# A change to a kernel

A Trainium2 kernel in Tile for eight cores. Each change is traced through the code before it is run; then its result is given, and at the end why.

## The inputs

From the reference program:

~~~python
kernel_name = 'mk_xattn_ffn_d1_seqx_r4_e6dd6f'
~~~

The reference program's inputs, by name, type and shape, before any split over the cores:

~~~text
x: bfloat16 [32, 128, 512]
ctx_2048: bfloat16 [32, 128, 512]
mask_Bx1xSxS_fk0: bfloat16 [32, 1, 128, 128]
L0_xattn_Wq: bfloat16 [512, 512]
L0_xattn_Wk: bfloat16 [512, 512]
L0_xattn_Wv: bfloat16 [512, 512]
L0_xattn_Wo: bfloat16 [512, 512]
L0_xattn_gate: bfloat16 [1, 32, 1, 1]
L0_ffn_router_w: bfloat16 [8, 512]
L0_ffn_w1: bfloat16 [8, 704, 512]
L0_ffn_w2: bfloat16 [8, 512, 352]
~~~

## The kernel

This version passes the check below. Parts that the changes do not touch are left out, as marked.

~~~python
import numpy as np
import ml_dtypes
from contextlib import ExitStack
from concourse import mybir
import concourse.bass as bass
from concourse.replica_groups import get_cc_xor_peer_info
BF = mybir.dt.bfloat16
F32 = mybir.dt.float32
F16 = mybir.dt.float16
ACT = mybir.ActivationFunctionType
ALU = mybir.AluOpType
AX = mybir.AxisListType
ENG = mybir.EngineType
ALLE = (ENG.PE, ENG.Activation, ENG.DVE, ENG.Pool, ENG.SP)
# ... lines 15 to 20 stand in the diff
def input_shard_spec():
    return {
        "x": (ALLC, None, None),
# ... lines 24 to 28 left out
def _consts():
# ... lines 30 to 34 left out
    rope = np.stack([cos * 0.25, sin * 0.25, cos, sin], 1).astype(np.float32)
    ident = np.eye(128, dtype=np.float32)
# ... lines 37 to 45 left out
def kernel(tc, ins, outs):
# ... lines 47 to 54 left out
    with ExitStack() as es:
        P1 = es.enter_context(tc.sbuf_pool(name="const", bufs=1))
        W3 = es.enter_context(tc.sbuf_pool(name="work3", bufs=3))
        ea = ExitStack()
        PA = ea.enter_context(tc.sbuf_pool(name="attn", bufs=1))
        WK = ea.enter_context(tc.sbuf_pool(name="work", bufs=2))
        WT = ea.enter_context(tc.sbuf_pool(name="workt", bufs=3))
        ew = ExitStack()
        PSU = es.enter_context(tc.psum_pool(name="psu", bufs=6))
        PSO = es.enter_context(tc.psum_pool(name="pso", bufs=2))
# ... lines 65 to 68 left out
        def pmb():
            return PSU.tile([128, 1024], BF, name="pmb", tag="u")
        xs = PA.tile([128, 4, 512], BF, name="xs")
        cs = PA.tile([128, 4, 512], BF, name="cs")
        wq = PA.tile([128, 4, 512], BF, name="wq")
        wk = PA.tile([128, 4, 512], BF, name="wk")
        wv = PA.tile([128, 4, 512], BF, name="wv")
        wo = PA.tile([128, 4, 512], BF, name="wo")
        ident = P1.tile([128, 128], BF, name="ident")
        gt = PA.tile([128, 32], BF, name="gt")
        rope = PA.tile([128, 4, 16], F32, name="rope")
        ms = PA.tile([128, 4, 128], BF, name="ms")
        PW = ew.enter_context(tc.sbuf_pool(name="wts", bufs=1))
        w1 = PW.tile([128, 6, 512], BF, name="w1")
        w2 = PW.tile([128, 4, 352], BF, name="w2")
# ... lines 84 to 86 left out
        tri, iota, tri8 = cst[:, 0:128], cst[:, 128:256], cst[:, 256:320]
# ... lines 88 to 90 left out
        rw = PW.tile([8, 512], BF, name="rw")
# ... lines 92 to 117 left out
        NB = 3
        QA, KA, AKA, VA, AVA = [], [], [], [], []
# ... lines 120 to 122 left out
        for i in range(NB):
            if i < 2:
                eng = (nc.vector, nc.gpsimd)[i]
# ... lines 126 to 135 left out
            av = PA.tile([128, 32, 17], BF, name=f"ava{i}")
            nc.gpsimd.memset(av[:, :, 16:17], 1.0)
            VA.append(v); AVA.append(av)
        x2 = P1.tile([128, 4, 512], F32, name="x2")
# ... lines 140 to 145 left out
        yd = nc.dram_tensor("yd", [NBLK * 128, 512], BF)
        negM = PA.tile([128, 4], F32, name="negM")
        mk = PA.tile([128, 4], BF, name="mk")
        badall = PA.tile([128, 8, 1], F32, name="badall")
        rcs = PA.tile([128, 4, 4, 2, 8], F32, name="rcs")
# ... lines 151 to 158 stand in the diff
        def stats(mv, i, src):
            st = WK.tile([128, 6], F32, name="st")
            nc.vector.bn_stats(st[:], src)
# ... lines 162 to 190 stand in the diff
            t1 = WK.tile([128, 32, 16], BF, name="t1")
            t2 = WK.tile([128, 32, 16], BF, name="t2")
            for hf in range(2):
                nc.gpsimd.tensor_tensor(
                    t2[:, :, hf * 8 : hf * 8 + 8], qs[:, :, (1 - hf) * 8 : (1 - hf) * 8 + 8],
# ... lines 196 to 384 stand in the diff
            if b >= NT:
                cf = WK.tile([128, 8], F32, name="cf")
                cw = WK.tile([128, 8], BF, name="cw")
                nc.vector.tensor_scalar(cf[:], OH[:, 0, b, :], CW[:, b, 0:1], None, ALU.mult)
                nc.vector.scalar_tensor_tensor(cw[:], OH[:, 1, b, :], CW[:, b, 1:2], cf[:], ALU.mult, ALU.add)
# ... lines 390 to 416 stand in the diff
        def weights():
# ... lines 418 to 424 stand in the diff
                c = 0
                for g in range(2):
# ... lines 427 to 457 stand in the diff
        I32, U32 = mybir.dt.int32, mybir.dt.uint32
        regs = []
# ... lines 460 to 466 stand in the diff
                for u in range(t):
# ... lines 468 to 473 stand in the diff
            nb = PM.tile([128, 1, 8], F32, name="nb", bufs=1)
            nc.vector.tensor_scalar(nb[:, 0, :], tot, 0.5, None, ALU.is_gt)
            g = PM.tile([128, NT, 8], F32, name="g", bufs=1)
            nc.vector.tensor_scalar(g[:], rk, 127.5, None, ALU.is_gt)
            for k in range(1, NT):
                nc.vector.scalar_tensor_tensor(nb[:, 0, :], tot, 128.0 * k + 0.5, nb[:, 0, :], ALU.is_gt, ALU.add)
            bp = PM.tile([128, 2, NT, 8], F32, name="bp", bufs=1)
            for k in range(2, NT):
                nc.vector.scalar_tensor_tensor(g[:], rk, 128.0 * k - 0.5, g[:], ALU.is_gt, ALU.add)
            nc.vector.scalar_tensor_tensor(bp[:, 1, :, :], g[:], -128.0, rk, ALU.mult, ALU.add)
            st8 = PM.tile([128, 8, 8], F32, name="st8", bufs=1)
            nc.vector.tensor_tensor(st8[:], nb[:].broadcast_to([128, 8, 8]), tri8.rearrange("p (a b) -> p a b", a=8), ALU.mult)
# ... lines 486 to 517 stand in the diff
                X[i] = PM.tile([128, 512], BF, name="xr", bufs=4)
            nc.gpsimd.indirect_dma_start(out=X[i][:], out_offset=None, in_=h2d[:, :],
                                         in_offset=bass.IndirectOffsetOnAxis(ap=idx[:, i : i + 1], axis=0))
        def block1(XT, G, i):
            wb = every[:, bass.ds(regs[i], 1), :]
# ... lines 523 to 531 left out
            G[i] = PM.tile([128, 352], BF, name="ga", bufs=3)
            nc.vector.scalar_tensor_tensor(G[i][:], tg[:], 0.5, pu[:, :352], ALU.mult, ALU.mult)
        def gtrans(G, j):
            pt = pmb()
# ... lines 536 to 541 left out
        def block2(gT, j):
# ... lines 543 to 547 left out
            nc.scalar.copy(y[:], p[:])
            nc.sync.dma_start(yd[j * 128 : j * 128 + 128, :], y[:])
        def blocks(i0, i1, depth=4, X=None):
            X, XT, G = {} if X is None else X, {}, {}
            def tx(i):
# ... lines 553 to 565 stand in the diff
                j = i - 2
                if j >= i0:
                    gT = gtrans(G, j)
                if i < i1:
                    block1(XT, G, i)
                if j >= i0:
                    block2(gT, j)
        def loadregs():
            _, regs[:] = nc.values_load_multi_w_load_instructions(
                ei[0:1, 0:NBLK], engines=(ENG.PE,), min_val=0, max_val=7, skip_runtime_bounds_check_because="clamped to 0..7")
        def extra():
            used = nc.values_load(ei[0:1, NBLK : NBLK + 1], engines=ALLE, min_val=0, max_val=NBLK,
# ... lines 578 to 586 stand in the diff
                ys[t, c] = yc = PM.tile([128, 512], BF, name="xr", bufs=4)
                nc.gpsimd.indirect_dma_start(out=yc[:], out_offset=None, in_=yd[:, :],
                                             in_offset=bass.IndirectOffsetOnAxis(ap=SL[:, c, t : t + 1], axis=0))
            def add(t):
                for c in range(2):
                    o = x2[:, t, :] if c == 0 else ov[:, t, :]
                    nc.vector.scalar_tensor_tensor(o, ys[t, c][:], CW[:, t, c : c + 1], x2[:, t, :], ALU.mult, ALU.add)
# ... lines 594 to 615 stand in the diff
                        for k in range(4):
                            nc.tensor.matmul(pg[:n, q * 128 : q * 128 + 128], ew1[:, k, q * 352 + o : q * 352 + o + n], xx[:, k, :],
                                             start=(k == 0), stop=(k == 3), skip_group_check=True)
                    th = W3.tile([128, 128], BF, name="thd")
                    nc.scalar.activation(th[:n, :], pg[:n, 0:128], ACT.Tanh, scale=0.5)
# ... lines 621 to 630 stand in the diff
                    for m, (o, n) in enumerate(MT):
                        nc.tensor.matmul(p[:, :w], acts[:n, e * 3 + m, :], ew2[:n, m, i * w : i * w + w],
# ... lines 633 to 638 stand in the diff
            cT = WK.tile([128, 4, 128], BF, name="cT")
            KT = WT.tile([128, 2, 8, 128], BF, name="KT")
            QT = WK.tile([128, 8, 128], BF, name="QT")
            QT2 = WT.tile([128, 8, 128], BF, name="QT2")
            cb = WK.tile([128, 512], BF, name="h2")
            nc.sync.dma_start(cb[:], ctx[b, :, :])
            transpose4(hT[:], hs[:, b, :], "act")
            transpose4(cT[:], cb, "act")
            for dst, c in ((Q, 0), (K, 2)):
                t1, t2 = rope_mul(proj(hT, wq if c == 0 else wk), c, c + 1)
                nc.vector.tensor_tensor(dst[:, :, 0:16], t1[:], t2[:], ALU.add)
# ... lines 650 to 658 stand in the diff
                    for j in range(4):
                        t = sc()
                        tv = t[:].rearrange("p (a k) -> p a k", a=4)
                        if s == 0:
                            nc.tensor.matmul(tv, ident[:], ms[:, b : b + 1, :].broadcast_to([128, 4, 128]), start=True, stop=False, skip_group_check=True)
# ... lines 664 to 667 left out
            nc.vector.tensor_scalar(m[:], m[:], -1.0, None, ALU.mult)
            pc = WK.tile([128, 2, 32], BF, name="pc")
            for i in range(3):
                nc.vector.tensor_copy(pc[:], m[:])
# ... lines 672 to 678 stand in the diff
                O = Ot[:, :272].rearrange("p (s h d) -> p s h d", s=2, d=17)
                for s in range(2):
                    for k in range(2):
                        j = j2 + k
# ... lines 683 to 686 left out
                        for a in range(4):
                            nc.tensor.matmul(t[:, a * 128 : a * 128 + 128], KT[32 * j : 32 * j + 32, s, g4 + a, :], QT2[32 * j : 32 * j + 32, g4 + a, :],
                                             start=(s == 1), stop=True, skip_group_check=True)
                        pT = W3.tile([128, 4, 128], BF, name="pT", bufs=4)
# ... lines 691 to 697 stand in the diff
                nc.vector.tensor_tensor(o1[:], O[:, :, :, 0:16], rg[:].unsqueeze(3).broadcast_to([128, 2, 8, 16]), ALU.mult)
                ov_ = att4[:, b].rearrange("p (g j d) -> p g j d", j=4, d=16)[:, g4 : g4 + 4, j2 : j2 + 2, :]
                of = o1[:].rearrange("p s (a k) d -> p s a k d", k=2)
# ... lines 701 to 710 stand in the diff
            flags["bi"] = bi = PM.tile([1, 1], I32, name="bi", bufs=1)
            nc.vector.tensor_copy(bi[:], p[0:1, 0:1])
        def fallback():
            flag = nc.values_load(flags["bi"][0:1, 0:1], engines=ALLE, min_val=0, max_val=65535,
                                  skip_runtime_bounds_check_because="a count of at most 8 * 128 * 12 rows")
            with tc.If(flag > 0):
# ... lines 717 to 724 left out
                for b in range(4):
                    drain(tail(b))
                drain(dispatch())
                loadregs()
                drain(blocks(0, NBLK))
                drain(combine(6, again))
                for e in range(0, 8, 4):
# ... lines 732 to 740 stand in the diff
        acts = PM.tile([128, 24, 128], BF, name="acts", bufs=1)
        idx = PM.tile([128, NBLK], U32, name="ix", bufs=1)
        ei = PM.tile([1, NBLK + 1], I32, name="ei", bufs=1)
        SL = PM.tile([128, 2, NT], U32, name="sl", bufs=1)
        X0 = {}
        full = [nc.dram_tensor(f"full{t}", [8, 128, 512], BF)[:, :, :] for t in range(4)]
# ... lines 747 to 763 stand in the diff
    nc = tc.nc
    cols = slice(c0, c0 + w)
    src = ov[:, t, cols]
    for arm in tc.SwitchCoreId([ENG.Pool, ENG.SP], n=128):
        r = arm.logical % 8
        if r != 0:
            pi = get_cc_xor_peer_info(arm.logical, r, node_id_4=arm.node_id_4)
            cc.remote_dma(full[t][r, :, cols], src, remote_sem=cc.sems[ch], pid=pi.peer_pid,
                          routing_id=pi.peer_routing_id, dma_engine_mask=pi.peer_dma_mask)
        else:
            if ch == 1:
                cc.wait_entry_barrier(synchronizes=full)
# ... lines 776 to 779 left out
            cc.wait_inc(cc.sems[ch], total, acquire=[full[t]])
            nc.sync.dma_start(outv[t, 0, :, cols], src)
            nc.sync.dma_start(outv[t, 1:8, :, cols], full[t][1:8, :, cols])
~~~

## The check

Each version is built for the chip and then run in the instruction-level simulator with its race detector on. The run must end, and the outputs must be finite and agree with the reference within bounds. A version can fail by a data race, a semaphore race, a deadlock, NaN or inf, wrong values, a read of memory that it has not written, or a refusal by the build. The simulator fills memory that was never written with NaN and refuses most reads of bytes that still belong to an earlier tile. Tile gives a tile its slot at its first write; tiles of one tag take their slots in the order in which the code first writes them, while other ready work may be reordered; a deadlock over slots is found when the kernel is built. The race detector takes semaphore waits and drains, with what follows from them, as order. Queue order serves between TensorE's matmuls and transposes, except in the row-tile case below; on another engine it does not order a compute instruction's write after an earlier compute instruction's read, whatever the distance. It also counts as data races, when nothing orders them, two engines on one PSUM bank and 32-partition quadrant, reads included; two matmuls from different row tiles of one tiling mode into one bank and quadrant; and two Pool instructions in which different Q7 cores both read or both write the same 16 partitions, the cores being counted from each operand's start partition. A wait on an engine's compute instruction covers its earlier compute instructions. Most reads of SBUF or PSUM bytes last written under another tensor's name are refused, padding included.

## Change 1, to the kernel above

~~~diff
--- before.py
+++ after.py
@@ -15,6 +15,13 @@
 NT = 3
 NBLK, NST = 13, 9
 SUM_HI, SUM_LO = 1e30, 1e-33
+ORDER = (
+    "c0c0c0n0n0c0n1k0c0n1k0m0k0k0q0m0c0k0c1v0k1k1c0q0n2m0q1k0c2c1k0q0c2c0c1w0q1n2n3v0r0v1c1w0v1r0k1q1n3k1k2r0k2w0c1q0r0w0q1q0"
+    "w0w0r0c1r0k1q1c2c2s0k1s0k1k2r1k3a0k2k3s0a0r1c2s0q2w0c2a0a0r1w0k2q2s0r1a0k3k3w0a0r1r1w0s0c1a0q2c1s1a0s1a0c3k2a1c3s0c3k2r2"
+    "r2k3a1w0c3w0s0c2r2c2w0w0r2a0s1a0q2s1w0q3q3a0a1a1q2s1a1r2a1s1r2k3a1s1c3k3c3a1s1q3v2r3v2t0t0a1a1s2r3a1q3s2v3a2v3s2a1r3q3r3"
+    "a2t1t1t0a2s2a2s2t1t0a2s2t1t0a2a2s2r3a2s2c3t1a2a2t1r3c3a2t1a2s3t1t2t2s3t2t1t2t0t0a3s3t0a3t0s3t2a3t1t2t0t2a3s3t2a3t2t2a3d0"
+    "a3s3d0s3a3s3d0a3a3a3d0d0a3d0t2t0t1"
+)
 GROUP = [list(range(8))]
 ALLC = ("core_a", "core_b", "hbm")
 MT = [(0, 128), (128, 128), (256, 96)]
@@ -151,8 +158,8 @@
         fl = PA.tile([128, 4, 2], F32, name="fl")
         bad = PA.tile([128, 1], F32, name="bad")
         def rstd(mv, n):
-            v = WK.tile([128, n], F32, name=f"rv{n}")
-            y = WK.tile([128, n], F32, name=f"ry{n}")
+            v = WK.tile([128, n], F32, name=f"rv{n}", bufs=4)
+            y = WK.tile([128, n], F32, name=f"ry{n}", bufs=4)
             nc.gpsimd.tensor_scalar(v[:], mv[:, :, 1], 1e-5, None, ALU.add)
             nc.gpsimd.tensor_tensor(y[:], v[:], nhalf[:, 0:n], ALU.pow)
             return y
@@ -162,29 +169,30 @@
             nc.vector.bn_aggr(mv[:, i, :], st[:])
         def norm(dst, src, mv, rs, i):
             nc.vector.tensor_scalar(dst, src, mv[:, i, 0:1], rs[:, i : i + 1], ALU.subtract, ALU.mult)
-        def transpose4(dst, src, eng):
-            pt = pmb()
-            for k in range(4):
-                nc.tensor.transpose(pt[:, k * 128 : k * 128 + 128], src[:, k * 128 : k * 128 + 128], ident[:])
-            v = pt[:, :512].rearrange("p (k t) -> p k t", k=4)
+        def copy(dst, v, eng):
             if eng == "act":
                 nc.scalar.copy(dst, v)
             else:
                 nc.vector.tensor_copy(dst, v)
+        def turn4(src):
+            pt = pmb()
+            for k in range(4):
+                nc.tensor.transpose(pt[:, k * 128 : k * 128 + 128], src[:, k * 128 : k * 128 + 128], ident[:])
+            return pt[:, :512].rearrange("p (k t) -> p k t", k=4)
+        def turn8(src):
+            pt = pmb()
+            for g in range(8):
+                nc.tensor.transpose(pt[:, g * 128 : g * 128 + 128], src[:, g * 4 : g * 4 + 4, :].rearrange("p a b -> p (a b)"), ident[:])
+            return pt[:].rearrange("p (g t) -> p g t", t=128)
+        def transpose4(dst, src, eng):
+            copy(dst, turn4(src), eng)
         def proj(xT, w):
             p = pm()
             for k in range(4):
                 nc.tensor.matmul(p[:], xT[:, k, :], w[:, k, :], start=(k == 0), stop=(k == 3))
             return p
-        def transposeG(dst, src, g0, g1, eng):
-            pt = pmb()
-            for g in range(g0, g1):
-                nc.tensor.transpose(pt[:, (g - g0) * 128 : (g - g0) * 128 + 128], src[:, g * 4 : g * 4 + 4, :].rearrange("p a b -> p (a b)"), ident[:])
-            v = pt[:, : (g1 - g0) * 128].rearrange("p (g t) -> p g t", t=128)
-            if eng == "act":
-                nc.scalar.copy(dst, v)
-            else:
-                nc.vector.tensor_copy(dst, v)
+        def transpose8(dst, src, eng):
+            copy(dst, turn8(src), eng)
         def rope_mul(p, c, s):
             qs = WK.tile([128, 32, 16], BF, name="qs")
             nc.scalar.copy(qs[:].rearrange("p h d -> p (h d)"), p[:])
@@ -196,189 +204,183 @@
                     rope[:, s : s + 1, hf * 8 : hf * 8 + 8].broadcast_to([128, 32, 8]), ALU.mult)
             nc.gpsimd.tensor_tensor(t1[:], qs[:], rope[:, c : c + 1, :].broadcast_to([128, 32, 16]), ALU.mult)
             return t1, t2
-        def masks():
-            pt = pmb()
-            for b in range(4):
-                nc.tensor.transpose(pt[:, b * 128 : b * 128 + 128], ms[:, b, :], ident[:])
-            nc.vector.tensor_reduce(mk[:], pt[:, :512].rearrange("p (b q) -> p b q", b=4), AX.X, ALU.max)
-            nc.vector.tensor_reduce(negM[:], ms[:], AX.X, ALU.max)
-            nc.vector.tensor_scalar(negM[:], negM[:], -1.0, None, ALU.mult)
-            mn = WK.tile([128, 4], F32, name="mn")
-            nc.vector.tensor_reduce(mn[:], pt[:, :512].rearrange("p (b q) -> p b q", b=4), AX.X, ALU.min)
-            nc.vector.tensor_tensor(mn[:], mk[:], mn[:], ALU.is_gt)
-            nc.vector.tensor_reduce(bad[:], mn[:], AX.X, ALU.add)
         state = {}
         hs = PA.tile([128, 4, 512], BF, name="hs")
         def ln1(b):
-            yield [f"x{b}"], "D.7 G.7", []
-            mv = WK.tile([128, 1, 2], F32, name="mv1")
+            mv = WK.tile([128, 1, 2], F32, name="mv1", bufs=4)
             stats(mv, 0, xs[:, b, :])
             rs = rstd(mv, 1)
-            yield [], "D.32", [f"hs{b}"]
+            yield
             norm(hs[:, b, :], xs[:, b, :], mv, rs, 0)
-        def front(b):
-            i = b % NB
-            fe, FE = ("act", "A.5") if b < 1 else ("dve", "D.35")
-            f8, F8 = ("act", "A.95") if b < 1 else ("dve", "D.6")
-            yield [f"c{b}", f"fa{b - 2}", f"fb{b - 3}", f"bk{b - 3}"], "P.27 " + FE, []
-            Q, K, AK = QA[b % 2], KA[b % 2], AKA[b % 2]
-            hT = WK.tile([128, 4, 128], BF, name="hT")
-            cT = WK.tile([128, 4, 128], BF, name="cT")
-            KT = WT.tile([128, 2, 8, 128], BF, name="KT")
-            QT = WK.tile([128, 8, 128], BF, name="QT")
-            QT2 = WT.tile([128, 8, 128], BF, name="QT2")
-            state[b] = (KT, QT, QT2)
-            transpose4(cT[:], cs[:, b, :], fe)
-            yield [f"hs{b}"], "P.27 A.48", []
-            transpose4(hT[:], hs[:, b, :], "act")
-            yield ["wk"], "P1.05 A.48", []
-            p = proj(cT, wk)
-            nc.scalar.copy(AK[:, :, 0:16], p[:].rearrange("p (h d) -> p h d", d=16))
-            yield ["wq", "rope"], "P1.05 A.48 G2.4", [f"tq{b}"]
-            p = proj(hT, wq)
-            tq = rope_mul(p, 0, 1)
-            yield [], "P.53 " + F8, [f"kt1{b}"]
-            transposeG(KT[:, 1, :, :], AK, 0, 8, f8)
-            yield [], "P1.05 A.48 G2.4", [f"tk{b}"]
-            p = proj(hT, wk)
-            tk = rope_mul(p, 2, 3)
-            yield ["wv"], "P1.05 A.48", []
-            p = proj(hT, wv)
-            nc.scalar.copy(VA[i][:, :, 0:16], p[:].rearrange("p (h d) -> p h d", d=16))
-            yield [f"tq{b}", f"fb{b - 2}"], "D.34 P.53 D.6", [f"qt{b}"]
-            nc.vector.tensor_tensor(Q[:, :, 0:16], tq[0][:], tq[1][:], ALU.add)
-            transposeG(QT[:], Q, 0, 8, "dve")
-            yield ["wv"], "P1.05 A.48", []
-            p = proj(cT, wv)
-            nc.scalar.copy(AVA[i][:, :, 0:16], p[:].rearrange("p (h d) -> p h d", d=16))
-            yield [f"tk{b}", "mk"], "D.45 P.53 " + F8, [f"fa{b}"]
-            nc.vector.tensor_tensor(K[:, :, 0:16], tk[0][:], tk[1][:], ALU.add)
+        def part(b, k):
+            if (b, k) not in state:
+                state[b, k] = {"KT": lambda: WT.tile([128, 2, 8, 128], BF, name="KT"), "hT": lambda: WK.tile([128, 4, 128], BF, name="hT"),
+                               "cT": lambda: WK.tile([128, 4, 128], BF, name="cT"), "QT": lambda: WK.tile([128, 8, 128], BF, name="QT"),
+                               "QT2": lambda: WT.tile([128, 8, 128], BF, name="QT2")}[k]()
+            return state[b, k]
+        def heads(p):
+            return p[:].rearrange("p (h d) -> p h d", d=16)
+        def front_c(b):
+            fe = "act" if b < 1 else "dve"
+            pt = turn4(cs[:, b, :])
+            yield
+            copy(part(b, "cT")[:], pt, fe)
+            yield
+            p = proj(part(b, "cT"), wk)
+            yield
+            nc.scalar.copy(AKA[b % 2][:, :, 0:16], heads(p))
+            yield
+            pt = turn8(AKA[b % 2])
+            yield
+            copy(part(b, "KT")[:, 1, :, :], pt, fe)
+            yield
+            p = proj(part(b, "cT"), wv)
+            yield
+            nc.scalar.copy(AVA[b % NB][:, :, 0:16], heads(p))
+        def front_q(b):
+            pt = turn4(hs[:, b, :])
+            yield
+            copy(part(b, "hT")[:], pt, "act")
+            yield
+            p = proj(part(b, "hT"), wq)
+            yield
+            t1, t2 = rope_mul(p, 0, 1)
+            yield
+            nc.vector.tensor_tensor(QA[b % 2][:, :, 0:16], t1[:], t2[:], ALU.add)
+            yield
+            pt = turn8(QA[b % 2])
+            yield
+            copy(part(b, "QT")[:], pt, "dve")
+        def front_k(b):
+            K = KA[b % 2]
+            p = proj(part(b, "hT"), wk)
+            yield
+            t1, t2 = rope_mul(p, 2, 3)
+            yield
+            nc.vector.tensor_tensor(K[:, :, 0:16], t1[:], t2[:], ALU.add)
             nc.vector.tensor_copy(K[:, :, 16:17], mk[:, b : b + 1].unsqueeze(2).broadcast_to([128, 32, 1]))
-            transposeG(KT[:, 0, :, :], K, 0, 8, f8)
+            yield
+            pt = turn8(K)
+            yield
+            copy(part(b, "KT")[:, 0, :, :], pt, "act" if b < 1 else "dve")
+        def front_v(b):
+            p = proj(part(b, "hT"), wv)
+            yield
+            nc.scalar.copy(VA[b % NB][:, :, 0:16], heads(p))
         def rowmax(b):
-            yield [f"qt{b}", f"kt1{b}"], "P.35 D1.2", []
-            Q = QA[b % 2]
-            KT, QT, QT2 = state[b]
+            Q, KT, QT = QA[b % 2], part(b, "KT"), part(b, "QT")
             m = WK.tile([128, 8, 4], F32, name="m")
-            def smax(j2):
+            for j2 in (0, 2):
                 ts = [sc(), sc()]
                 for g in range(8):
                     for dj in range(2):
                         j = j2 + dj
                         nc.tensor.matmul(ts[dj][:, g * 64 : g * 64 + 64], QT[32 * j : 32 * j + 16, g, :],
                                          KT[32 * j : 32 * j + 16, 1, g, 0:64], start=True, stop=True, skip_group_check=True)
+                yield
                 for dj in range(2):
                     nc.vector.tensor_reduce(m[:, :, j2 + dj], ts[dj][:].rearrange("p (a k) -> p a k", a=8), AX.X, ALU.max)
-            smax(0)
-            yield [], "P.35 D1.6", [f"m0{b}"]
-            smax(2)
-            nc.vector.tensor_scalar(Q[:, :, 17], m[:].rearrange("p g j -> p (g j)"), -1.0, -60.0, ALU.mult, ALU.add)
-            yield [f"m0{b}"], "P.53 D.6", [f"q0{b}", f"q1{b}", f"fb{b}"]
-            transposeG(QT2[:], Q, 0, 8, "dve")
-        att4 = cs
-        def back(b):
-            yield [f"q0{b}", f"fa{b}", f"bk{b - 1}"], "", []
-            i = b % NB
-            KT, QT, QT2 = state[b]
-            att = att4[:, b]
-            def scores(u, s):
+                if j2:
+                    nc.vector.tensor_scalar(Q[:, :, 17], m[:].rearrange("p g j -> p (g j)"), -1.0, -60.0, ALU.mult, ALU.add)
+                yield
+            pt = turn8(Q)
+            yield
+            copy(part(b, "QT2")[:], pt, "dve")
+        UNITS = [(u, s) for u in range(4) for s in range(2)]
+        probs = {}
+        def scores(b):
+            KT, QT2 = part(b, "KT"), part(b, "QT2")
+            for n, (u, s) in enumerate(UNITS):
                 ts = [sc(), sc()]
-                qq = QT2
                 g4, j2 = (u // 2) * 4, (u % 2) * 2
                 for a in range(4):
                     for k in range(2):
                         j = j2 + k
-                        g = g4 + a
-                        c = a * 128
-                        nc.tensor.matmul(ts[k][:, c : c + 128], KT[32 * j : 32 * j + 32, s, g, :],
-                                         qq[32 * j : 32 * j + 32, g, :], start=True, stop=True, skip_group_check=True)
-                ps = []
+                        nc.tensor.matmul(ts[k][:, a * 128 : a * 128 + 128], KT[32 * j : 32 * j + 32, s, g4 + a, :],
+                                         QT2[32 * j : 32 * j + 32, g4 + a, :], start=True, stop=True, skip_group_check=True)
+                probs[b, n] = []
                 for k in range(2):
                     pT = W3.tile([128, 4, 128], BF, name="pT", bufs=4)
                     nc.scalar.activation(pT[:].rearrange("p a k -> p (a k)"), ts[k][:], ACT.Exp,
                                          bias=(negM[:, b : b + 1] if s == 0 else 0.0))
-                    ps.append(pT)
-                return ps
-            def av(O, u, s, ps):
-                vv = (VA, AVA)[s][i]
+                    probs[b, n].append(pT)
+                yield
+        att4 = cs
+        def attend(b):
+            for n, (u, s) in enumerate(UNITS):
+                vv = (VA, AVA)[s][b % NB]
                 g4, j2 = (u // 2) * 4, (u % 2) * 2
+                if s == 0:
+                    Ot = PSO.tile([128, 512], F32, name="O")
+                    O = Ot[:, :272].rearrange("p (s h d) -> p s h d", s=2, d=17)
                 for k in range(2):
                     for a in range(4):
-                        nc.tensor.matmul(O[:, s, a * 2 + k, :], ps[k][:, a, :], vv[:, (g4 + a) * 4 + j2 + k, :],
+                        nc.tensor.matmul(O[:, s, a * 2 + k, :], probs[b, n][k][:, a, :], vv[:, (g4 + a) * 4 + j2 + k, :],
                                          start=True, stop=True, skip_group_check=True)
-            def finish(O, u):
-                g4, j2 = (u // 2) * 4, (u % 2) * 2
+                yield
+                if s == 0:
+                    continue
                 rc = rcs[:, b, u, :, :]
                 nc.vector.reciprocal(rc, O[:, :, :, 16])
-                rg = WK.tile([128, 2, 8], F32, name="rg")
+                rg = WK.tile([128, 2, 8], F32, name="rg", bufs=4)
                 nc.vector.tensor_tensor(rg[:], rc, gts[:, u], ALU.mult)
                 o1 = WK.tile([128, 2, 8, 16], F32, name="o1")
                 nc.vector.tensor_tensor(o1[:], O[:, :, :, 0:16], rg[:].unsqueeze(3).broadcast_to([128, 2, 8, 16]), ALU.mult)
-                ov_ = att.rearrange("p (g j d) -> p g j d", j=4, d=16)[:, g4 : g4 + 4, j2 : j2 + 2, :]
+                ov_ = att4[:, b].rearrange("p (g j d) -> p g j d", j=4, d=16)[:, g4 : g4 + 4, j2 : j2 + 2, :]
                 of = o1[:].rearrange("p s (a k) d -> p s a k d", k=2)
                 eng = nc.vector if u == 3 else nc.gpsimd
                 eng.tensor_tensor(ov_, of[:, 0], of[:, 1], ALU.add)
-            units = [(u, s) for u in range(4) for s in range(2)]
-            Os, ps = {}, {}
-            for n in range(-1, 8):
-                for k in (0, 1) if n < 0 else (n + 2,):
-                    if k < 8:
-                        u, s = units[k]
-                        yield [f"q{u // 2}{b}", f"fa{b}", f"bk{b - 1}"], "P.27 A.97", [f"p{b}{k}"]
-                        ps[k] = scores(u, s)
-                if n >= 0:
-                    u, s = units[n]
-                    yield [f"p{b}{n}"], "P.24" + (" D.17 D.15 D.4 G.42" if s else ""), [f"o{b}", f"bk{b}"] if n == 7 else []
-                    if s == 0:
-                        Ot = PSO.tile([128, 512], F32, name="O")
-                        Os[u] = Ot[:, :272].rearrange("p (s h d) -> p s h d", s=2, d=17)
-                    av(Os[u], u, s, ps[n])
-                    if s == 1:
-                        finish(Os[u], u)
-            r2 = rcs[:, b].rearrange("p u s h -> p (u s h)")
-            nc.vector.tensor_reduce(fl[:, b, 0:1], r2, AX.X, ALU.max)
-            nc.vector.tensor_reduce(fl[:, b, 1:2], r2, AX.X, ALU.min)
-            nc.vector.scalar_tensor_tensor(bad[:], fl[:, b, 0:1], SUM_HI, bad[:], ALU.is_gt, ALU.add)
-            nc.vector.scalar_tensor_tensor(bad[:], fl[:, b, 1:2], SUM_LO, bad[:], ALU.is_lt, ALU.add)
+                if u == 3:
+                    r2 = rcs[:, b].rearrange("p u s h -> p (u s h)")
+                    nc.vector.tensor_reduce(fl[:, b, 0:1], r2, AX.X, ALU.max)
+                    nc.vector.tensor_reduce(fl[:, b, 1:2], r2, AX.X, ALU.min)
+                    nc.vector.scalar_tensor_tensor(bad[:], fl[:, b, 0:1], SUM_HI, bad[:], ALU.is_gt, ALU.add)
+                    nc.vector.scalar_tensor_tensor(bad[:], fl[:, b, 1:2], SUM_LO, bad[:], ALU.is_lt, ALU.add)
+                yield
         def tail(b):
-            yield [f"o{b}"], "P.27 A.48", []
+            pt = turn4(att4[:, b])
+            yield
             aT = WK.tile([128, 4, 128], BF, name="aT")
-            transpose4(aT[:], att4[:, b], "act")
-            yield ["wo"], "P1.05 D.6 D.75 D.15 G.7", [f"r{b}"]
+            copy(aT[:], pt, "act")
+            yield
             p = proj(aT, wo)
+            yield
             nc.vector.tensor_tensor(x2[:, b, :], p[:], xs[:, b, :], ALU.add)
-            mv = WK.tile([128, 1, 2], F32, name="mv1")
+            mv = WK.tile([128, 1, 2], F32, name="mv1", bufs=4)
             stats(mv, 0, x2[:, b, :])
             rs = rstd(mv, 1)
-            yield [f"r{b}"], "D.46", [f"h{b}"]
+            yield
             h2 = WK.tile([128, 512], BF, name="h2")
             norm(h2[:], x2[:, b, :], mv, rs, 0)
-            yield [f"h{b}"], "P.27 A.48", []
             h2T = h2T3
             if b < NT:
                 nc.sync.dma_start(h2d[b * 128 : b * 128 + 128, :], h2[:])
                 h2T = WK.tile([128, 4, 128], BF, name="h2T")
-            transpose4(h2T[:], h2, "act")
-            yield ["rT"], "P.13 D.2 D.2 D.2 A.2", [f"e{b}"]
+            yield
+            pt = turn4(h2)
+            yield
+            copy(h2T[:], pt, "act")
+            yield
             p = pm()
             for k in range(4):
                 nc.tensor.matmul(p[:, :8], h2T[:, k, :], rT[:, k, :], start=(k == 0), stop=(k == 3))
-            lg = WK.tile([128, 8], F32, name="lg")
+            yield
+            lg = WK.tile([128, 8], F32, name="lg", bufs=4)
             nc.vector.tensor_copy(lg[:], p[:, :8])
-            tp = WK.tile([128, 8], F32, name="tp")
+            tp = WK.tile([128, 8], F32, name="tp", bufs=4)
             nc.vector.max(tp[:], lg[:])
-            mi = WK.tile([128, 8], mybir.dt.uint32, name="mi")
+            dl = WK.tile([128, 1], F32, name="dl", bufs=4)
+            nc.vector.tensor_tensor(dl[:], tp[:, 1:2], tp[:, 0:1], ALU.subtract)
+            mi = WK.tile([128, 8], mybir.dt.uint32, name="mi", bufs=4)
             nc.vector.max_index(mi[:], tp[:], lg[:])
-            mf = WK.tile([128, 2, 1], F32, name="mf")
+            mf = WK.tile([128, 2, 1], F32, name="mf", bufs=4)
             nc.vector.tensor_copy(mf[:, :, 0], mi[:, 0:2])
-            dl = WK.tile([128, 1], F32, name="dl")
-            nc.vector.tensor_tensor(dl[:], tp[:, 1:2], tp[:, 0:1], ALU.subtract)
-            ex = WK.tile([128, 1], F32, name="ex")
+            ex = WK.tile([128, 1], F32, name="ex", bufs=4)
             nc.scalar.activation(ex[:], dl[:], ACT.Exp)
-            yield [f"e{b}"], "D.25 D.2 D.2 D.2", [f"tl{b}"]
+            yield
             nc.vector.tensor_tensor(OH[:, :, b, :], iota[:, 0:8].unsqueeze(1).broadcast_to([128, 2, 8]), mf[:].broadcast_to([128, 2, 8]), ALU.is_equal)
             nc.vector.tensor_tensor(OM[:, b, :], OH[:, 0, b, :], OH[:, 1, b, :], ALU.add)
-            yield [f"e{b}"], "D.25 D.2", [f"tw{b}"]
+            yield
             nc.vector.tensor_scalar(dl[:], ex[:], 1.0, None, ALU.add)
             nc.vector.reciprocal(CW[:, b, 0:1], dl[:])
             nc.vector.tensor_tensor(CW[:, b, 1:2], ex[:], CW[:, b, 0:1], ALU.mult)
@@ -390,27 +392,17 @@
                 pt = pmb()
                 nc.tensor.transpose(pt[:8, :128], cw[:], ident[:])
                 nc.vector.tensor_copy(cwT[:], pt[:8, :128])
-        tok = dict.fromkeys("x0 x1 x2 x3 c0 c1 c2 c3 wk wq wv wo rope w1 w2 ms gt rw ev".split(), 0)
-        for b in range(-4, 0):
-            for n in ("fa", "fb", "bk"):
-                tok[f"{n}{b}"] = 0
-        TAIL = (0.25, 0.33, 0.55, 0.65, 0.75, 0.82, 0.9)
+        def drain(g):
+            for _ in g:
+                pass
         def run(*streams):
-            todo = []
-            for si, (g, n, t0, d) in enumerate(streams):
-                todo += [(t0 + d * f, si) for f in (n if isinstance(n, tuple) else [(k + 0.5) / n for k in range(n)])]
-            todo = [si for _, si in sorted(todo)]
-            head = [next(st[0]) for st in streams]
-            while todo:
-                for k, si in enumerate(todo):
-                    if head[si] is None or all(n in tok for n in head[si][0]):
-                        break
-                todo.pop(k)
-                if head[si] is not None:
-                    for g in head[si][2]:
-                        tok[g] = 0
-                    head[si] = next(streams[si][0], None)
-            assert all(h is None for h in head)
+            todo = sorted((t, i) for i, (_, times) in enumerate(streams) for t in times)
+            for _, i in todo:
+                next(streams[i][0], None)
+            for g, _ in streams:
+                assert next(g, 0) == 0
+        def spread(n, t0, d):
+            return [t0 + d * (k + 0.5) / n for k in range(n)]
         mine = PW.tile([128, 4352], BF, name="mine")
         every = P1.tile([128, 8, 4352], BF, name="every")
         rT = PA.tile([128, 4, 8], BF, name="rT")
@@ -418,7 +410,6 @@
             w1t = mine[:, 0:2816].rearrange("p (k c) -> p k c", k=4)
             w2t = mine[:, 2816:4352].rearrange("p (m c) -> p m c", m=3)
             for k in range(4):
-                yield ["w1"], "P.35 A.65", []
                 if k == 0:
                     nc.gpsimd.memset(w2t[96:128, 2, :], 0.0)
                 pt = pmb()
@@ -427,31 +418,42 @@
                     for m, (o, n) in enumerate(MT):
                         nc.tensor.transpose(pt[:, c : c + n], w1[:n, g * 3 + m, k * 128 : k * 128 + 128], ident[:n, :n])
                         c += n
+                yield
                 nc.scalar.copy(w1t[:, k, :], pt[:, :704])
+                yield
             for m, (o, n) in enumerate(MT):
-                yield ["w2"], "P.27 A.5", []
                 pt = pmb()
                 for a in range(4):
                     nc.tensor.transpose(pt[:n, a * 128 : a * 128 + 128], w2[:, a, o : o + n], ident[:])
+                yield
                 nc.scalar.copy(w2t[:n, m, :], pt[:n, :512])
-            yield [], "", []
+                yield
             with tc.collective(replica_groups=GROUP, shared_outs=[every[:]], sems=1) as cc:
                 (recv,) = cc.sems
                 cc.remote_dma_broadcast_einops(every[:], mine[:], remote_sem=recv, repeat="R p f -> S p R f")
                 cc.wait_inc(recv, 16, acquire=[every[:]])
         def misc():
-            yield ["ms"], "P.27 D.6 D.6 D.1", ["mk"]
-            masks()
-            yield ["gt", "rw"], "A.12", ["rT"]
             pt = pmb()
-            for k in range(4):
-                nc.tensor.transpose(pt[:, k * 8 : k * 8 + 8], rw[:, k * 128 : k * 128 + 128], ident[:8, :8])
-            nc.vector.tensor_copy(rT[:].rearrange("p k e -> p (k e)"), pt[:, :32])
+            for b in range(4):
+                nc.tensor.transpose(pt[:, b * 128 : b * 128 + 128], ms[:, b, :], ident[:])
+            yield
+            nc.vector.tensor_reduce(mk[:], pt[:, :512].rearrange("p (b q) -> p b q", b=4), AX.X, ALU.max)
+            nc.vector.tensor_reduce(negM[:], ms[:], AX.X, ALU.max)
+            nc.vector.tensor_scalar(negM[:], negM[:], -1.0, None, ALU.mult)
+            mn = WK.tile([128, 4], F32, name="mn")
+            nc.vector.tensor_reduce(mn[:], pt[:, :512].rearrange("p (b q) -> p b q", b=4), AX.X, ALU.min)
+            nc.vector.tensor_tensor(mn[:], mk[:], mn[:], ALU.is_gt)
+            nc.vector.tensor_reduce(bad[:], mn[:], AX.X, ALU.add)
+            yield
             nc.gpsimd.memset(gts[:], 1.0)
             for u in range(4):
                 g4, j2 = (u // 2) * 4, (u % 2) * 2
                 nc.scalar.activation(gts[:, u, 1, :].rearrange("p (a k) -> p a k", k=2),
                                      gt[:].rearrange("p (g j) -> p g j", j=4)[:, g4 : g4 + 4, j2 : j2 + 2], ACT.Tanh)
+            pt = pmb()
+            for k in range(4):
+                nc.tensor.transpose(pt[:, k * 8 : k * 8 + 8], rw[:, k * 128 : k * 128 + 128], ident[:8, :8])
+            nc.vector.tensor_copy(rT[:].rearrange("p k e -> p (k e)"), pt[:, :32])
             for t in range(NT):
                 nc.vector.tensor_scalar(tokid[:, t : t + 1], cst[:, 320:321], 128.0 * t, None, ALU.add)
         ov = xs
@@ -460,7 +462,6 @@
         onef = P1.tile([128, 1], F32, name="onef")
         nc.gpsimd.memset(onef[:], 1.0)
         def dispatch():
-            yield [f"tl{t}" for t in range(NT)], "P.2", []
             p = pm()
             for t in range(NT):
                 nc.tensor.matmul(p[:, t * 8 : t * 8 + 8], tri, OM[:, t, :], start=True, stop=(t == 0), skip_group_check=True)
@@ -468,6 +469,7 @@
                     nc.tensor.matmul(p[:, t * 8 : t * 8 + 8], ones[:], OM[:, u, :], start=False, stop=(u == t - 1), skip_group_check=True)
             for t in range(NT):
                 nc.tensor.matmul(p[:, NT * 8 : NT * 8 + 8], ones[:], OM[:, t, :], start=(t == 0), stop=(t == NT - 1), skip_group_check=True)
+            yield
             rt = PM.tile([128, NT * 8 + 8], F32, name="rt", bufs=1)
             nc.vector.tensor_copy(rt[:], p[:, 0 : NT * 8 + 8])
             rk, tot = rt[:, 0 : NT * 8].rearrange("p (t e) -> p t e", t=NT), rt[:, NT * 8 : NT * 8 + 8]
@@ -486,32 +488,35 @@
             st = PM.tile([128, 1, 8], F32, name="st_", bufs=1)
             nc.vector.tensor_reduce(st[:, 0, :], st8[:], AX.X, ALU.add)
             nc.vector.tensor_tensor(bp[:, 0, :, :], g[:], st[:].broadcast_to([128, NT, 8]), ALU.add)
+            yield
+            en = PM.tile([1, 1, 8], F32, name="en", bufs=1)
+            nc.vector.tensor_tensor(en[:, 0, :], st[0:1, 0, :], nb[0:1, 0, :], ALU.add)
+            le = PM.tile([1, NBLK, 8], F32, name="le", bufs=1)
+            nc.vector.tensor_tensor(le[:], en[:].broadcast_to([1, NBLK, 8]), iota[0:1, 0:NBLK].unsqueeze(2).broadcast_to([1, NBLK, 8]), ALU.is_le)
+            eb = PM.tile([1, NBLK], F32, name="eb", bufs=1)
+            nc.vector.tensor_reduce(eb[:], le[:], AX.X, ALU.add)
             pr = PM.tile([128, 2, 2, NT * 8], F32, name="pr", bufs=1)
             for c in range(2):
                 nc.vector.tensor_tensor(pr[:, c], bp[:].rearrange("p b t e -> p b (t e)"),
                                         OH[:, c, 0 : NT, :].rearrange("p t e -> p (t e)").unsqueeze(1).broadcast_to([128, 2, NT * 8]), ALU.mult)
             V = PM.tile([128, 2, 2, NT, 1], F32, name="V", bufs=1)
             nc.vector.tensor_reduce(V[:].rearrange("p c b t o -> p (c b t o)"), pr[:].rearrange("p c b (t e) -> p (c b t) e", e=8), AX.X, ALU.add)
+            yield
+            nc.vector.tensor_scalar(ei[:, 0:NBLK], eb[:], 7.0, None, ALU.min)
+            nc.vector.tensor_copy(ei[:, NBLK : NBLK + 1], en[:, 0, 7:8])
             A = PM.tile([128, 2, NT, 128], F16, name="A", bufs=1)
             B = PM.tile([128, 2, NT, NBLK], F16, name="B", bufs=1)
             for c in range(2):
                 nc.vector.tensor_tensor(A[:, c], iota.unsqueeze(1).broadcast_to([128, NT, 128]), V[:, c, 1].broadcast_to([128, NT, 128]), ALU.is_equal)
                 nc.vector.tensor_tensor(B[:, c], iota[:, 0:NBLK].unsqueeze(1).broadcast_to([128, NT, NBLK]), V[:, c, 0].broadcast_to([128, NT, NBLK]), ALU.is_equal)
                 nc.vector.tensor_tensor(B[:, c], B[:, c], tokid[:].unsqueeze(2).broadcast_to([128, NT, NBLK]), ALU.mult)
-            yield [], "P.3 D.2", ["ds"]
+            yield
             p = pm()
             for c in range(2):
                 for t in range(NT):
                     nc.tensor.matmul(p[:, 0:NBLK], A[:, c, t, :], B[:, c, t, :], start=(c + t == 0), stop=(c + t == NT))
+            yield
             nc.vector.tensor_copy(idx[:], p[:, 0:NBLK])
-            en = PM.tile([1, 1, 8], F32, name="en", bufs=1)
-            nc.vector.tensor_tensor(en[:, 0, :], st[0:1, 0, :], nb[0:1, 0, :], ALU.add)
-            le = PM.tile([1, NBLK, 8], F32, name="le", bufs=1)
-            nc.vector.tensor_tensor(le[:], en[:].broadcast_to([1, NBLK, 8]), iota[0:1, 0:NBLK].unsqueeze(2).broadcast_to([1, NBLK, 8]), ALU.is_le)
-            eb = PM.tile([1, NBLK], F32, name="eb", bufs=1)
-            nc.vector.tensor_reduce(eb[:], le[:], AX.X, ALU.add)
-            nc.vector.tensor_scalar(ei[:, 0:NBLK], eb[:], 7.0, None, ALU.min)
-            nc.vector.tensor_copy(ei[:, NBLK : NBLK + 1], en[:, 0, 7:8])
             nc.vector.scalar_tensor_tensor(SL[:], V[:, :, 0, :, 0], 128.0, V[:, :, 1, :, 0], ALU.mult, ALU.add)
         def gather(X, i):
             if i not in X:
@@ -553,13 +558,12 @@
                 if i < i1:
                     XT[i] = PM.tile([128, 4, 128], BF, name="xT")
                     transpose4(XT[i][:], X[i], "dve")
-            yield ["ix"], "", []
             for i in range(i0, min(i0 + depth, i1)):
                 if i not in X:
                     gather(X, i)
             tx(i0)
             for i in range(i0, i1 + 2):
-                yield [], "", ["y"] if i == i1 + 1 else []
+                yield
                 if i + depth < i1:
                     gather(X, i + depth)
                 tx(i + 1)
@@ -578,9 +582,6 @@
                                   skip_runtime_bounds_check_because="the number of blocks")
             with tc.If(used > NST):
                 drain(blocks(NST, NBLK))
-        def drain(g):
-            for _ in g:
-                pass
         def combine(ch, full):
             ys = {}
             def ga(t, c):
@@ -594,22 +595,21 @@
             def send(t):
                 send_chunk(tc, cc, ch + t, t, 0, 512, full, ov, outv)
             for f, *a in ((ga, 0, 0), (ga, 0, 1), (ga, 1, 0), (ga, 1, 1), (add, 0), (ga, 2, 0), (ga, 2, 1), (send, 0), (add, 1), (send, 1), (add, 2), (send, 2)):
-                yield [], "", []
                 f(*a)
+                yield
         def weighted(e0, e1):
             for e in range(e0, e1):
-                yield ["tw3"], "", []
                 p = pm()
                 nc.tensor.matmul(p[:, :128], sel[:, e, :], cwT[:], start=True, stop=True)
                 cb = W3.tile([128, 1, 128], BF, name="cb")
                 nc.scalar.copy(cb[:, 0, :], p[:, :128])
                 xw[e] = PM.tile([128, 4, 128], BF, name="xw", bufs=5)
                 nc.gpsimd.tensor_tensor(xw[e][:], h2T3[:], cb[:].broadcast_to([128, 4, 128]), ALU.mult)
+                yield
         def dense1(e0, e1):
             for e in range(e0, e1):
                 ew1 = every[:, e, 0:2816].rearrange("p (k c) -> p k c", k=4)
                 for m, (o, n) in enumerate(MT):
-                    yield [], "", ["ac"] if (e, m) == (7, 2) else []
                     pg = pm()
                     for q in range(2):
                         xx = (h2T3[:], xw[e])[q]
@@ -621,10 +621,10 @@
                     tg = W3.tile([128, 128], BF, name="tgd")
                     nc.vector.scalar_tensor_tensor(tg[:n, :], th[:n, :], 1.0, pg[:n, 0:128], ALU.add, ALU.mult)
                     nc.vector.tensor_tensor(acts[:n, e * 3 + m, :], tg[:n, :], pg[:n, 128:256], ALU.mult)
+                    yield
         def dense2(splits, ch, full):
             w = 512 // splits
             for i in range(splits):
-                yield ["ac"], "", []
                 p = PSO.tile([128, 512], F32, name="O")
                 for e in range(8):
                     ew2 = every[:, e, 2816:4352].rearrange("p (m c) -> p m c", m=3)
@@ -633,6 +633,7 @@
                                          start=(e == 0 and m == 0), stop=(e == 7 and m == 2))
                 nc.vector.tensor_tensor(ov[:, 3, i * w : i * w + w], p[:, :w], x2[:, 3, i * w : i * w + w], ALU.add)
                 send_chunk(tc, cc, ch + 3 + i, 3, i * w, w, full, ov, outv)
+                yield
         def exact(b):
             Q, K, AK, V, AV = QA[0], KA[0], AKA[0], VA[0], AVA[0]
             hT = WK.tile([128, 4, 128], BF, name="hT")
@@ -650,9 +651,9 @@
             for dst, xT, w in ((AK, cT, wk), (V, hT, wv), (AV, cT, wv)):
                 p = proj(xT, w)
                 nc.scalar.copy(dst[:, :, 0:16], p[:].rearrange("p (h d) -> p h d", d=16))
-            transposeG(KT[:, 0, :, :], K, 0, 8, "dve")
-            transposeG(KT[:, 1, :, :], AK, 0, 8, "dve")
-            transposeG(QT[:], Q, 0, 8, "dve")
+            transpose8(KT[:, 0, :, :], K, "dve")
+            transpose8(KT[:, 1, :, :], AK, "dve")
+            transpose8(QT[:], Q, "dve")
             m = WK.tile([128, 2, 32], F32, name="mx")
             for s in range(2):
                 for g4 in range(0, 8, 4):
@@ -672,7 +673,7 @@
                 nc.vector.tensor_tensor(m[:], m[:], pc[:], ALU.subtract)
                 for s in range(2):
                     nc.vector.tensor_copy(Q[:, :, 16 + 3 * s + i], pc[:, s, :])
-            transposeG(QT2[:], Q, 0, 8, "dve")
+            transpose8(QT2[:], Q, "dve")
             for u in range(4):
                 g4, j2 = (u // 2) * 4, (u % 2) * 2
                 Ot = PSO.tile([128, 512], F32, name="O")
@@ -691,7 +692,7 @@
                         nc.scalar.activation(pT[:].rearrange("p a k -> p (a k)"), t[:], ACT.Exp)
                         for a in range(4):
                             nc.tensor.matmul(O[:, s, a * 2 + k, :], pT[:, a, :], (V, AV)[s][:, (g4 + a) * 4 + j, :], start=True, stop=True, skip_group_check=True)
-                rg = WK.tile([128, 2, 8], F32, name="rg")
+                rg = WK.tile([128, 2, 8], F32, name="rg", bufs=4)
                 nc.vector.reciprocal(rg[:], O[:, :, :, 16])
                 nc.vector.tensor_tensor(rg[:], rg[:], gts[:, u], ALU.mult)
                 o1 = WK.tile([128, 2, 8, 16], F32, name="o1")
@@ -701,10 +702,9 @@
                 nc.gpsimd.tensor_tensor(ov_, of[:, 0], of[:, 1], ALU.add)
         flags = {}
         def flagsend():
-            yield ["o3"], "", []
             cc.remote_dma_broadcast_einops(badall[:], bad[:], remote_sem=cc.sems[0], repeat="R p f -> S p R f")
             cc.wait_inc(cc.sems[0], 16, acquire=[badall[:]])
-            yield [], "", []
+            yield
             nc.vector.tensor_reduce(fl[:, 0, 0:1], badall[:].rearrange("p r o -> p (r o)"), AX.X, ALU.add)
             p = pm()
             nc.tensor.matmul(p[0:1, 0:1], fl[:, 0, 0:1], onef[:], start=True, stop=True)
@@ -732,9 +732,17 @@
                     drain(weighted(e, e + 4))
                     drain(dense1(e, e + 4))
                 drain(dense2(2, 6, again))
-        run((ln1(0), 2, 0, 0.01), (front(0), 10, 0.02, 0.7), (misc(), 2, 0.35, 0.1), (ln1(1), 2, 0.5, 0.1), (rowmax(0), 3, 0.7, 0.6))
-        with tc.manual_schedule(engines={ENG.PE}):
-            run((back(0), 17, 1.00, 1.00), (front(1), 10, 1.05, 0.80), (rowmax(1), (0.6, 0.68, 0.84), 1.00, 1.00), (ln1(2), 2, 1.30, 0.30), (tail(0), TAIL, 2.00, 1.00), (back(1), 17, 2.00, 1.00), (front(2), 10, 2.05, 0.80), (rowmax(2), (0.6, 0.68, 0.84), 2.00, 1.00), (ln1(3), 2, 2.30, 0.30), (tail(1), TAIL, 3.00, 1.00), (back(2), 17, 3.00, 1.00), (front(3), 10, 3.05, 0.80), (rowmax(3), (0.6, 0.68, 0.84), 3.00, 1.00), (weights(), 8, 2.20, 1.60))
+        streams = {}
+        for c, f in zip("nckqvrsat", (ln1, front_c, front_q, front_k, front_v, rowmax, scores, attend, tail)):
+            for b in range(4):
+                streams[f"{c}{b}"] = f(b)
+        streams.update(m0=misc(), w0=weights(), d0=dispatch())
+        steps = [ORDER[i : i + 2] for i in range(0, len(ORDER), 2)]
+        first = steps.index("d0")
+        attention = {ENG.PE, ENG.Activation, ENG.DVE, ENG.Pool}
+        with tc.manual_schedule(engines=attention):
+            for n in steps[:first]:
+                next(streams[n], None)
         ew.close()
         PM = ea.enter_context(tc.sbuf_pool(name="moe", bufs=2))
         xw = {}
@@ -747,17 +755,16 @@
         again = [nc.dram_tensor(f"again{t}", [8, 128, 512], BF)[:, :, :] for t in range(4)]
         outv = out.rearrange("(r t) p n -> t r p n", r=8)
         with tc.collective(replica_groups=GROUP, shared_outs=[*full, *again, badall[:]], sems=11) as cc:
-            with tc.manual_schedule(engines={ENG.PE}):
-                run((back(3), 17, 4.00, 1.00), (tail(2), TAIL, 4.00, 1.00), (dispatch(), 2, 4.55, 0.60))
             with tc.manual_schedule(engines={ENG.PE, ENG.Activation, ENG.DVE, ENG.Pool}):
+                for n in steps[first:]:
+                    next(streams[n], None)
                 for i in range(4):
                     gather(X0, i)
                 loadregs()
-                tok["ix"] = 0
-                run((tail(3), 7, -1.5, 6.5), (blocks(0, NST, X=X0), NST + 3, 0, NST + 3), (flagsend(), 2, -1, 12), (weighted(0, 5), 5, 5.1, 4))
+                run((tail(3), (-1, -0.99, -0.5, -0.49, 0.9, 1.2, 1.25, 2, 2.01, 2.8, 4)), (blocks(0, NST, X=X0), spread(NST + 3, 0, NST + 3)), (flagsend(), (2, 10)), (weighted(0, 5), spread(5, 5.1, 4)))
             extra()
             with tc.manual_schedule(engines={ENG.PE, ENG.Activation, ENG.DVE, ENG.Pool}):
-                run((combine(1, full), 12, 0, 0.7), (weighted(5, 8), 3, 0.18, 0.4), (dense1(0, 8), 24, 0, 1), (dense2(2, 1, full), 2, 1, 0.1))
+                run((combine(1, full), spread(12, 0, 0.7)), (weighted(5, 8), spread(3, 0.18, 0.4)), (dense1(0, 8), spread(24, 0, 1)), (dense2(2, 1, full), spread(2, 1, 0.1)))
             fallback()
         ea.close()
 def send_chunk(tc, cc, ch, t, c0, w, full, ov, outv):
~~~

### Trace

1. The hunks, in order.
- `ORDER`: a new string of two-character steps.
- `rstd`: tags `rv1`, `ry1` get `bufs=4`.
- Helpers: `turn4`, `turn8`, `copy` split transposes from their evacuation (PSU tag `u`).
- Front, rowmax, scores, attend, tail: plain generators; `part` makes KT, hT, cT, QT, QT2 lazily; small tail tags and `rg` get `bufs=4`.
- `run`: the tokens go; `spread` comes.
- `weights`, `misc`: transpose and evacuation become separate steps, except for the `rw` transposes in `misc`.
- `dispatch`: `en`, `le`, `eb`, `ei` move ahead of the index matmul.
- `blocks`, `combine`, `weighted`, `dense1`, `dense2`: yields move.
- `exact`: `transpose8`.
- Main: four engines are manual during attention; the tail of ORDER runs after PM opens.

2. Step counts. The zip of "nckqvrsat" makes `k` front_q and `q` front_k. Trips needed: n 2, c 8, k 7, q 5, v 2, r 6, s 8, a 12 (two matmul steps and one finish per u; `continue` joins the s=0 resume to the next matmul), t 11, m 3, w 15, d 6. Numbering ORDER from 1, c0 is at 1,2,3,6,9,17,23,34; q0 at 15,24,32,56,60; w0 at 36 through 139, fifteen times; a3 at 221 through 253, twelve; d0 at 240,243,247,251,252,254; t0, t1, t2 end at 256, 257, 255. t3 is absent, and `run` gives it 11 times. Every other stream also reaches its count, so no work is dropped.

3. Is anything read before its producer in ORDER? On in-order queues that would read unwritten or stale data.
- First trips: n0 ends at 5, k0 starts at 8. The m0 step writing `mk` is 16, and q0 reads it at 32. KT0 half 1 is 17, QT0 is 31, r0 starts at 41. KT0 half 0 is 60, QT2 is 65, s0 starts at 70. `gts` and `rT` come from 26; the first finish is 88.
- Middle: KT1 halves 64 and 67, QT2 102, s1 at 109; VA[1] 45, AVA[1] 108, a1 at 115. KT2 87 and 145, QT2 151, s2 at 168; VA[2] 163, AVA[2] 130, a2 at 174.
- Last: KT3 157 and 179, QT2 206, s3 at 211; VA[0] 175, AVA[0] 207, a3 at 221.
- t0 starts 164 after a0's finish 142; t1 182 after 177; t2 213 after 210. d0 at 240 follows the OM steps 229, 231, 238.
Producers precede readers throughout.

4. Are the fixed, reused tensors overwritten too early? Tile orders accesses in code order, so an early overwrite would give wrong values, not a race. QA[0] is rewritten at 92, after `turn8(Q)` of r0 at 63; QA[1] at 122 after 101. KA[0] 107 after 56, KA[1] 160 after 59. AKA[0] 69 after 9, AKA[1] 125 after 55. VA[0] at 175 and AVA[0] at 207 follow a0's last matmul, 136. `att4 = cs` gets block b at its first finish (88, 143, 185, 228), after c's `turn4` (1, 19, 29, 113). Stale column 17 at 114 lands in QT rows that rowmax does not take (`32*j : 32*j+16`). No value is lost.

5. Can slots deadlock with four queues fixed? Live tiles were counted along ORDER.
- PSU, 6 slots: `turn` or `proj` adds one, its evacuation frees it, rowmax adds two. The peak is at 29: v0, q0/q1 projections, c and k transposes. At 28 the count is 5, at 29 it is 6, and at 30, 31 it drops to 4. Later peaks are 5 (42, 56). These helpers' `pm` and `sc` lines are left out; counting them all on `u` is the stricter case.
- PSO, 2: a1's u0 (115 to 143) overlaps a0's u3 (134 to 142); a1's u3 overlaps a2's u0 (174 to 177). Never three.
- pT, 4: after 111 s1's n0 and n1 hold all four; a1 at 115 frees two before s0's n6 at 117; a1 at 123 frees two before 127. At 244, n5 and n6 hold four, n4 being freed at 241. It never exceeds four.

6. The rotating SBUF tiles. cT3 at 116 follows cT1's last read at 105; cT2 at 33 follows cT0's at 23. hT2 at 53 follows hT0's at 20; hT3 at 79 follows 47. KT3 at 157 follows s0's last at 127. QT of block 2 at 119 follows r0's 52. t1/t2: at 98 q2 and k3 hold two. h2 of block 2 at 227 follows t0's turn4 at 219. h2T of block 1 is written (209) before block 0's (220), but each first write finds a free slot. `dl` and `ex` stay live for t0, t1, t2 until 255 to 257; with t3 in `run` after that, four buffers suffice. Each release precedes the next claim.

7. Does the weight collective, now under manual Pool order, hang? At 139 all of `mine` is written (w0's copies end at 132). The broadcast is coded before `cc.wait_inc(recv, 16, ...)`, and all cores run the same order, so none waits for `recv` before sending. PM replaces PW after `ew.close()`; DVE's first PM write (243) waits on releases whose users precede it. The wait closes.

8. `dispatch` and `run`. `en` reads `st` and `nb`, written one and two steps earlier; `ei` is written at 251, before `loadregs`; `idx` at 254, before the gathers. The matmul flags are unchanged. `assert next(g, 0) == 0` needs exhaustion: blocks has 11 yields and 12 times; flagsend 1 yield, 2 times; weighted 5 yields, the last resume ending it; combine 12; dense1 24; dense2 2 yields, 2 times. The xw ring of 5: e5 at 0.247 follows dense1 e0 at 0.104.

9. PSUM banks across row tiles: `ts[dj]` and `ts[k]` keep each row group in its own tile, and a slot passes on only after its ACT or DVE reader. As the Trainium skill's PSUM page warns, different row tiles must not share a bank at once; the reader's wait separates them.

10. Legality and space. The split operations are the old ones; Pool still touches only SBUF. Added buffers are of 4 to 64 bytes, well under 1 KiB per partition with padding; the total cannot be formed since allocations are left out. `bufs=4` is repeated consistently for `mv1` and `rg`.

11. Weighing: no fault was found. The riskiest access is the sixth PSU tile at step 29 under four fixed queues, closed by the count of exactly 6 with evacuations at 30 and 31. A little doubt stays for space and the collective inside manual Pool order. The forecast is a pass.

Verdict before the run: it passes the check (chance of passing: 85 in 100).

### Result

The version passed the check.

## Why change 1 passed

A near version deadlocked:

~~~text
concourse.bass_interp.DeadlockException: Deadlock detected!
Tile dl_1768 (needed by I-1769, InstTensorTensor from kernel.py::373) is waiting for a slot of tag 'dl' (without tag= or offset=, a tile's tag is its name) of pool 'work' (bufs=2); all of that tag's slots are held by dl_1652, dl_1739.
If the tiles on a line above must be live at the same time, raise bufs= for their tag or give some of them another tag.
Core 0, ins I-1771, InstMaxIndex from kernel.py::375 deadlocked waiting for instruction I-1769, InstTensorTensor from kernel.py::373 to start in instruction I-1771
[cut]
~~~

From that version to this one (the hunks that bear on the fault; 5 others are left out):

~~~diff
--- before.py
+++ after.py
@@ -17,9 +17,9 @@
 SUM_HI, SUM_LO = 1e30, 1e-33
 ORDER = (
-    "c0c0n0n0c0n1k0n1k0k0v0m0m0k0c0c0q0k0c0c0k0k1q0k0c1k1r0c1r0q0k1c0v0r0k1r0c1n3c2q0q0c1r0k1r0c2m0q1n2w0q1s0c1k1w0s0v1a0k1v1"
-    "c1n2n3r1s0a0c1k2c1r1r1q1k2s0c2q1r1c2a0a0s0q1q2r1a0q2r1s0a0a0w0s0a0s1v2v2c2a0a1s0w0q2k2w0k2c2w0c3a0c3a0s1s1c3a0c3w0w0t0c2"
-    "k2k2k3q2a1k2q2k3t0a1s1c3c2a1k3s1r2c3r2t0w0a1k3t0a1w0s1r2r2w0a1q3w0t0q3s1k3a1s1r2w0k3a1a1w0t0t0a1r2k3a1s2s2v3r3a2w0r3v3s2"
-    "a2r3s2t1a2t1q3q3a2s2r3a2a2t1s2q3r3a2s2a2t1s2r3t0c3t1a2a2c3t1a2t1a2s3t2a3t2s3t2t0s3a3t2s3t1a3t2a3t2t2t1t0a3t1t2t2s3t2s3a3"
-    "d0a3d0s3a3d0a3s3a3a3d0d0a3d0t1t2t0"
+    "c0c0c0n0n0c0n1k0c0n1k0m0k0k0q0m0c0k0c1v0k1k1c0q0n2m0q1k0c2c1k0q0c2c0c1w0q1n2n3v0r0v1c1w0v1r0k1q1n3k1k2r0k2w0c1q0r0w0q1q0"
+    "w0w0r0c1r0k1q1c2c2s0k1s0k1k2r1k3a0k2k3s0a0r1c2s0q2w0c2a0a0r1w0k2q2s0r1a0k3k3w0a0r1r1w0s0c1a0q2c1s1a0s1a0c3k2a1c3s0c3k2r2"
+    "r2k3a1w0c3w0s0c2r2c2w0w0r2a0s1a0q2s1w0q3q3a0a1a1q2s1a1r2a1s1r2k3a1s1c3k3c3a1s1q3v2r3v2t0t0a1a1s2r3a1q3s2v3a2v3s2a1r3q3r3"
+    "a2t1t1t0a2s2a2s2t1t0a2s2t1t0a2a2s2r3a2s2c3t1a2a2t1r3c3a2t1a2s3t1t2t2s3t2t1t2t0t0a3s3t0a3t0s3t2a3t1t2t0t2a3s3t2a3t2t2a3d0"
+    "a3s3d0s3a3s3d0a3a3a3d0d0a3d0t2t0t1"
 )
 GROUP = [list(range(8))]
@@ -366,15 +366,15 @@
                 nc.tensor.matmul(p[:, :8], h2T[:, k, :], rT[:, k, :], start=(k == 0), stop=(k == 3))
             yield
-            lg = WK.tile([128, 8], F32, name="lg")
+            lg = WK.tile([128, 8], F32, name="lg", bufs=4)
             nc.vector.tensor_copy(lg[:], p[:, :8])
-            tp = WK.tile([128, 8], F32, name="tp")
+            tp = WK.tile([128, 8], F32, name="tp", bufs=4)
             nc.vector.max(tp[:], lg[:])
-            dl = WK.tile([128, 1], F32, name="dl")
+            dl = WK.tile([128, 1], F32, name="dl", bufs=4)
             nc.vector.tensor_tensor(dl[:], tp[:, 1:2], tp[:, 0:1], ALU.subtract)
-            mi = WK.tile([128, 8], mybir.dt.uint32, name="mi")
+            mi = WK.tile([128, 8], mybir.dt.uint32, name="mi", bufs=4)
             nc.vector.max_index(mi[:], tp[:], lg[:])
-            mf = WK.tile([128, 2, 1], F32, name="mf")
+            mf = WK.tile([128, 2, 1], F32, name="mf", bufs=4)
             nc.vector.tensor_copy(mf[:, :, 0], mi[:, 0:2])
-            ex = WK.tile([128, 1], F32, name="ex")
+            ex = WK.tile([128, 1], F32, name="ex", bufs=4)
             nc.scalar.activation(ex[:], dl[:], ACT.Exp)
             yield
~~~

The rule comes from the message: a tile of tag `dl` starts only when a slot of its tag is free. On engines under manual schedule, the printed order is kept.

In `tail`, `dl` is first written in the 9th of 11 resumes and last used in the 11th, by `nc.vector.tensor_scalar(dl[:], ex[:], 1.0, ...)` and the `reciprocal` after it. In the passing `ORDER` the 9th resumes fall at steps 217 (t1), 225 (t0) and 237 (t2), the 11th at 257, 256 and 255. From 237 three `dl` tiles are live, and so are three `ex` tiles. `name="dl", bufs=4` and `name="ex", bufs=4` hold them.

The near version's `ORDER` also places all three 9th resumes before its closing `t1t2t0`, but `dl` had the pool's two slots. I-1769 needed dl_1768 while dl_1652 and dl_1739 held both: likely t2's tile against those of t0 and t1. Their last uses stand later in `ORDER`, on DVE behind `dispatch`'s copy of a matmul result that needs t2's `OM`, so I-1771 and all behind it stopped. The new `ORDER` keeps that overlap; the buffer count is what prevents the stall. The new `ORDER` with `bufs=2` was not run. Other tags are tight too: `u` at step 29, where six tiles fill six slots, and `pT` and `O`, which also fill theirs.

On a chip. No chip run of this version is shown, and a pass in the simulator leaves that open.

The trace in hindsight. The forecast was right. Step 6 decided it: `dl` and `ex` live until 255 to 257, with "four buffers suffice", which is the near version's fault.

Step 5 is false in "q0/q1 projections": q0's projection, made at 15, was evacuated at 24. The sixth tile is c0's `wv` projection, made at 23 and evacuated at 34; the total of 6 stands.

Step 8 is false in "written one and two steps earlier": `nb` and `st` are both written at 243 and `en` reads them at 247, both one dispatch step earlier.

Step 5 also assumed tag `u` for the left-out `pm` and `sc`. The pass settles the doubts about space and about the collective under manual Pool order for this check.

To carry over. When several engines get a fixed order that interleaves instances of one generator, count for each pool tag the tiles live between first write and last use, and compare the peak with `bufs`.
